# A change to a kernel

A Trainium2 kernel in raw Bass. Each change is traced through the code before it is run; then its result is given, and at the end why.

## The inputs

From the reference program:

~~~python
kernel_name = 'mk_decoder_preln_d1_seqx_r8_c416c8'
~~~

The reference program's inputs, by name, type and shape:

~~~text
x: float32 [64, 64, 128]
ctx_1024: float32 [64, 64, 128]
mask_BxSxS2_if1: int32 [64, 64, 64]
L0_attn_wq: float32 [128, 128]
L0_attn_bq: float32 [128]
L0_attn_wk: float32 [128, 128]
L0_attn_bk: float32 [128]
L0_attn_wv: float32 [128, 128]
L0_attn_bv: float32 [128]
L0_attn_wo: float32 [128, 128]
L0_attn_bo: float32 [128]
L0_xattn_qw: float32 [128, 128]
L0_xattn_qb: float32 [128]
L0_xattn_kw: float32 [128, 128]
L0_xattn_kb: float32 [128]
L0_xattn_vw: float32 [128, 128]
L0_xattn_vb: float32 [128]
L0_xattn_ow: float32 [128, 128]
L0_xattn_ob: float32 [128]
L0_ffn_centroids: float32 [8, 128]
L0_ffn_ln_g: float32 [8, 128]
L0_ffn_ln_b: float32 [8, 128]
L0_ffn_w1: float32 [8, 512, 128]
L0_ffn_b1: float32 [8, 512]
L0_ffn_w2: float32 [8, 128, 512]
L0_ffn_b2: float32 [8, 128]
~~~

## The kernel

This version passes the check below. Parts that the changes do not touch are left out, as marked.

~~~python
import concourse.bass as bass
from concourse import mybir
from contextlib import ExitStack
B, S, D, H = 64, 64, 128, 16
HD = D // H
E, F = 8, 512
P = 128
T = B * S
NT = T // P
CHUNK = 512
UNITS = CHUNK // P
SEQS = CHUNK // S
NCH = T // CHUNK
# ... lines 14 to 24 left out
CAP = T + P
SPARE = FT - NT
PADS = (E + SPARE) * P
WCOLS = F + F + FC + D
PH = 4
ITERS = NCH // 2
# ... lines 31 to 38 left out
def decoder_layer(nc, x, tok_ids, pad_ids, ctx_in, mask_q, mask_k, wts, bias_cols, bv_cols, bo_rows, consts, centro, ln_g, ln_b,
                  w1t, w2t, b1c, b2, out):
    f32, f16, bf16, i32 = mybir.dt.float32, mybir.dt.float16, mybir.dt.bfloat16, mybir.dt.int32
    ALU, ACT, AX = mybir.AluOpType, mybir.ActivationFunctionType, mybir.AxisListType
    es = ExitStack()
    with es:
# ... lines 45 to 48 left out
        xs_dram = nc.dram_tensor("sorted_in", (E * CAP + SPARE * P, D + 1), f32, kind="Internal").ap()
        ys_dram = nc.dram_tensor("results", (T + PADS, D), f32, kind="Internal").ap()
# ... lines 51 to 63 left out
        bor = sb("bor", [1, 2, D])
        bo_eff = sb("bo_eff", [P, 2, D])
# ... lines 66 to 71 left out
        xin = [sb(f"xin{i}", [P, UNITS, D]) for i in range(2)]
        cin = [sb(f"cin{i}", [P, UNITS, D]) for i in range(2)]
        x1 = [sb(f"x1_{i}", [P, UNITS, D]) for i in range(2)]
        xb = [sb(f"xb{i}", [P, UNITS, D]) for i in range(2)]
# ... lines 76 to 81 left out
        mraw = [sb(f"mraw{i}", [P, 2, UNITS, S], i32) for i in range(2)]
# ... lines 83 to 89 left out
        xn = sb("xn", [P, UNITS, D])
# ... lines 91 to 109 left out
        x2 = sb("x2", [P, NT, D])
        pads = sb("pads", [P, E + SPARE])
        toks = sb("toks", [P, NT])
        xhat = [sb(f"xhat{i}", [P, UNITS, D + 1]) for i in range(2)]
        ybuf = wpack[:, :, :].rearrange("p e c -> p (e c)")[:, 0:NT * D].rearrange("p (t d) -> p t d", d=D)
# ... lines 115 to 119 left out
        xl = late_sb(2, UNITS, D)
# ... lines 121 to 126 left out
        oh = sb("oh", [P, E, UNITS])
        inc = sb("inc", [P, E, UNITS])
        row = [sb(f"row{i}", [P, E, UNITS]) for i in range(4)]
        carry = sb("carry", [P, E])
        posf = sb("posf", [P, UNITS])
        pos = [sb(f"pos{i}", [P, UNITS], i32) for i in range(2)]
# ... lines 133 to 145 left out
        et = sb("et", [P, FT], i32)
        trow = sb("trow", [P, FT], i32)
        padrow = sb("padrow", [P, E], i32)
        padsrc = late_sb(0, E, D + 1)
        wb = [kbd_mem[i // 3][:, (i % 3) * 2 * WCOLS:(i % 3 + 1) * 2 * WCOLS].bitcast(f32) for i in range(4)] + [late_sb(2, WCOLS)]
        xt = [late_sb(0, D + 1) for i in range(RING)]
        xtT = [late_sb(1, P) for i in range(2)]
        hT = [late_sb(i, FC, P) for i in range(2)]
        yt = [late_sb(2, D + 1) for i in range(RING)]
# ... lines 155 to 163 left out
        spare, ln_own, ln_stats, rstd_own, rstd_ok = sem("spare"), sem("ln_own"), sem("ln_stats"), sem("rstd_own"), sem("rstd_ok")
        xn_ok, xb_ok = sem("xn_ok"), sem("xb_ok")
        p_mm, p_read = sem("p_mm"), [sem("p_read0"), sem("p_read1")]
        rope_ok, hi_ok, lo_ok = sem("rope_ok"), sem("hi_ok"), sem("lo_ok")
        kbd_ok = sem("kbd_ok")
        a_mm, mx_ok, b_mm, exp_ok, pv_mm = sem("a_mm"), sem("mx_ok"), sem("b_mm"), sem("exp_ok"), sem("pv_mm")
        rden_ok, on_ok, ot_mm, ot_ok, wo_mm, res_ok = (sem("rden_ok"), sem("on_ok"), sem("ot_mm"), sem("ot_ok"),
                                                       sem("wo_mm"), sem("res_ok"))
        b1_mm, b1_ok = sem("b1_mm"), sem("b1_ok")
        mv3_own, mv3_ok, r_own, r_ok = sem("mv3_own"), sem("mv3_ok"), sem("r_own"), sem("r_ok")
        xl_ok = sem("xl_ok")
        xhat_ok, base_ok = sem("xhat_ok"), sem("base_ok")
        table, route, amax_ok, sig_ok, oh_ok, rank_mm, rank_ok, et_ok = (sem("table"), sem("route"), sem("amax_ok"), sem("sig_ok"), sem("oh_ok"),
                                                                  sem("rank_mm"), sem("rank_ok"), sem("et_ok"))
        scattered, scaled = [sem("scattered0"), sem("scattered1")], sem("scaled")
        route2, pads_ok, pad_out, tok_ok, pos_seen = sem("route2"), sem("pads_ok"), sem("pad_out"), sem("tok_ok"), sem("pos_seen")
        wb_in = [sem(f"wb_in{r}") for r in range(RING)]
        xt_in = [sem(f"xt_in{r}") for r in range(RING)]
        yt_out = [sem(f"yt_out{r}") for r in range(RING)]
        xtT_mm, xtT_ok, h_mm, relu_act, relu_dve, y_mm, y_ok = (sem("xtT_mm"), sem("xtT_ok"), sem("h_mm"), sem("relu_act"),
                                                                sem("relu_dve"), sem("y_mm"), sem("y_ok"))
        yg_in = [sem(f"yg_in{c}") for c in range(NT // 4)]
        pad_in, yt_taken = sem("pad_in"), sem("yt_taken")
        out_ok, out_done = sem("out_ok"), sem("out_done")
        B1_COL = H * (HD + 1)
        wflat = wpack[:, :, :].rearrange("p e c -> p (e c)")
# ... lines 190 to 197 stand in the diff
        CROSS_ITEMS = [n for step in STEPS_CROSS for part in step for n in part]
        def items(k):
            return SELF_ITEMS if k % PH < 2 else CROSS_ITEMS
        def step_items(k, u, when):
            return (STEPS_SELF if k % PH < 2 else STEPS_CROSS)[u][when]
        BODY_USES = 2 * len(SELF_ITEMS) + 2 * len(CROSS_ITEMS)
        def pad_experts(engine, e0, e1):
            for e in range(e0, e1):
                first = engine.value_load(padrow[0:1, e:e + 1], min_val=e * CAP, max_val=e * CAP + T)
                engine.dma_start(xs_dram[bass.ds(first, P), :], padsrc[:, e, :]).then_inc(pad_out, 16)
        def finish_place(it, k, name):
            if isinstance(it, int) and it == ITERS - 1:
                return PH, {"L": "T", "A": "K", "R": "Kr"}[name] if k < PH else {"L": "Q", "A": "Qr", "R": "SK0"}[name]
            return k + 1, name
        def finished(it, k):
            return it * 2 + (k - 2)
        def place(k, item):
            return sum(len(items(j)) for j in range(k)) + items(k).index(item)
        def pbank(k, item):
            return place(k, item) % 2
        def written(it, k, item):
            return it * BODY_USES + (place(k, item) + 1)
        def earlier_read(it, k, item):
            return it * (BODY_USES // 2) + place(k, item) // 2
        def read_out(it, k, item):
            return it * (BODY_USES // 2) + (place(k, item) // 2 + 1)
        block = es.enter_context(nc.Block())
        @block.sync
        def _(sp):
            def load_x(row, k):
                sp.dma_start(xin[k % 2][:, :, :],
                             x[bass.ds(row, CHUNK), :].rearrange("(u p) d -> p u d", p=P)).then_inc(x_in[k % 2], 16)
            def load_ctx(row, k):
                sp.dma_start(cin[k % 2][:, :, :],
                             ctx_in[bass.ds(row, CHUNK), :].rearrange("(u p) d -> p u d", p=P)).then_inc(c_in[k % 2], 16)
            def load_masks(row, k):
                for side, m in enumerate((mask_q, mask_k)):
                    sp.dma_start(mraw[k % 2][:, side, :, :],
                                 m[bass.ds(row, CHUNK), :].rearrange("(u p) s -> p u s", p=P)).then_inc(m_in[k % 2], 16)
            sp.dma_start(cst[:, :], consts).then_inc(w_in, 16)
            load_x(0 * CHUNK, 0)
# ... lines 239 to 252 left out
            for e in range(E):
                sp.dma_start(wpack[:, e, F:2 * F].rearrange("p (c d) -> p c d", c=FC),
                             w2t[e, :, :].rearrange("(c p) d -> p c d", p=P)).then_inc(ffw_in, 16)
                sp.dma_start(wpack[:, e, 2 * F + FC:WCOLS], b2[e:e + 1, :].to_broadcast([P, D])).then_inc(ffw_in, 16)
            with sp.Fori(0, ITERS - 1) as it:
                for k in range(2):
                    row = ((it + 1) * 2 + k) * CHUNK
                    sp.wait_ge(xn_ok, it * PH + (k + 3))
                    load_x(row, k)
                    sp.wait_ge(p_mm, written(it, k + 2, "C"))
                    load_ctx(row, k + 2)
                    sp.wait_ge(madd_ok, it * 2 + (k + 1))
                    load_masks(row, k + 2)
# ... lines 266 to 272 left out
            def load_tile(tile, r):
                expert = sp.value_load(et[0:1, bass.ds(tile, 1)], min_val=0, max_val=E - 1)
                col = sp.snap(expert * WCOLS)
                sp.dma_start(wb[r][:, :], wflat[:, bass.ds(col, WCOLS)]).then_inc(wb_in[r], 16)
# ... lines 277 to 297 left out
        def _(pe):
            def item(it, k, name):
                if name in "LAR":
                    if k > PH - 1:
                        {"L": transpose_rows, "A": affinity, "R": ranks}[name](it, k - 1)
                    else:
                        pe.wait_ge(p_read[pbank(k, name)], earlier_read(it, k, name))
                        pe.sem_inc(p_read[pbank(k, name)], 1)
# ... lines 306 to 308 left out
                par, bk = k % 2, bankP[pbank(k, name)]
                if place(k, name) > 1 or k > 0:
                    pe.wait_ge(p_read[pbank(k, name)], earlier_read(it, k, name))
                self_attn = k % PH < 2
                src = xnT if self_attn else cxT
                if name == "T":
# ... lines 315 to 321 left out
                elif name[0] == "S":
                    part, g = "KQ".index(name[1]), int(name[2])
# ... lines 324 to 328 left out
                elif name in ("V0", "V1"):
                    for j in range(4):
                        seq = 4 * int(name[1]) + j
                        last = nc.tensor.matmul(bk[:, j * D:(j + 1) * D], src[:, seq, :, :].rearrange("p a s -> p (a s)"),
                                                w[:, WV if self_attn else XV, :], start=True, stop=True)
                else:
                    for n in {"K": ("T",) if self_attn else ("C",), "Q": () if self_attn else ("T",)}.get(name, ()):
                        pe.wait_ge(p_read[pbank(k, n)], read_out(it, k, n))
                    wi = {"Q": WQ, "Qr": WQR, "K": WK, "Kr": WKR}[name] if self_attn else {"Q": XQ, "K": XK}[name]
                    last = nc.tensor.matmul(bk[:, :].rearrange("p (b s) -> p b s", b=SEQS), w[:, wi, :], (xnT if name[0] == "Q" else src)[:, :, 0, :], start=True, stop=True)
                last.then_inc(p_mm, 1)
            UB = PH * UNITS
            def bank_for(it, k, name):
                kk, nm = finish_place(it, k, name)
                pe.wait_ge(p_read[pbank(kk, nm)], earlier_read(it, kk, nm))
                return bankP[pbank(kk, nm)]
            def transpose_rows(it, k):
                bk = bank_for(it, k, "L")
# ... lines 347 to 350 left out
            def affinity(it, k):
                bk = bank_for(it, k, "A")
                kl, nl = finish_place(it, k, "L")
                pe.wait_ge(p_read[pbank(kl, nl)], read_out(it, kl, nl))
# ... lines 355 to 357 left out
            def ranks(it, k):
                bk = bank_for(it, k, "R")
                pe.wait_ge(oh_ok, finished(it, k))
                ohf = oh[:, :, :].rearrange("p e t -> p (e t)")
                nc.tensor.matmul(bk[:, 0:E * UNITS], tri, ohf, start=True, stop=True)
                nc.tensor.matmul(bk[:, E * UNITS:2 * E * UNITS], ones[:, :], ohf, start=True, stop=True).then_inc(p_mm, 1)
            def scores(it, k, u):
# ... lines 365 to 369 left out
                if u == 0:
                    for name in ("SQ2", "SQ3"):
                        pe.wait_ge(p_read[pbank(k, name)], read_out(it, k, name))
                for h in range(2):
# ... lines 374 to 376 left out
                    if cross:
                        nc.tensor.matmul(bankA[h][:, :], idb[:, :], madd[par][:, 0, u, :].unsqueeze(1).broadcast_to([P, 8, S]),
# ... lines 379 to 387 left out
            def scores_t(it, k, u, b):
# ... lines 389 to 393 left out
                for pr in range(PAIRS):
                    for t in range(2):
                        nc.tensor.matmul(bankB[b][t * S:(t + 1) * S, pr * S:(pr + 1) * S],
                                         mx[u % 2][:, 2 * pr + t:2 * pr + t + 1].broadcast_to([P, S]),
# ... lines 398 to 402 left out
                if k % PH > 1:
                    last = nc.tensor.matmul(bankB[b][:, :], dupid[b][:, :, :].rearrange("p a s -> p (a s)"),
                                            madd[par][:, 1, u, :].unsqueeze(1).broadcast_to([P, PAIRS, S]),
                                            start=False, stop=True, skip_group_check=True)
                last.then_inc(b_mm, 1)
            def attend(it, k, u):
                par = k % 2
                if u % 2 == 0:
                    name = "V1" if u else "V0"
                    pe.wait_ge(p_read[pbank(k, name)], read_out(it, k, name))
# ... lines 413 to 431 left out
                    for c in range(FC):
                        last = nc.tensor.matmul(bankO[:, B1_COL + e * FC + c:B1_COL + e * FC + c + 1],
                                                w1raw[:, e, c * P:(c + 1) * P], lnb[:, e:e + 1], start=True, stop=True)
                last.then_inc(b1_mm, 1)
            pe.sem_inc(pv_mm, PV0)
            for s in (ot_mm, b_mm, h_mm):
                pe.sem_inc(s, START)
            pe.sem_inc(y_mm, Y0)
            pe.wait_ge(w_in, 80)
            pe.wait_ge(setup_dve, 8)
            for a in range(2):
                nc.tensor.matmul(bankY[:, a * P:(a + 1) * P], bvc[:, a:a + 1].broadcast_to([P, P]), w[:, WO if a == 0 else XO, :],
                                 start=True, stop=False)
                last = nc.tensor.matmul(bankY[:, a * P:(a + 1) * P], ones[0:1, :], bor[0:1, a, :], start=False, stop=True)
            last.then_inc(bo_mm, 1)
            for name in items(0)[:-1]:
                item(0, 0, name)
            scores(0, 0, 0)
            pe.wait_ge(bo_done, 1)
            hidden_bias(0, E // 2)
            def phase(it, k, last=False):
                for u in range(UNITS):
                    ahead = not last
                    scores_t(it, k, u, 0)
                    if k or u:
                        out_transpose(it, *((k, u - 1) if u else (k - 1, UNITS - 1)))
# ... lines 458 to 464 stand in the diff
                    if ahead or u < UNITS - 1:
# ... lines 466 to 475 stand in the diff
                    for name in step_items(k + 1, u, 2) if ahead else ():
                        item(it, k + 1, name)
            phase(0, 0)
            with pe.Fori(0, ITERS - 1) as it:
                for k in range(1, PH + 1):
                    phase(it, k)
            for k in range(1, PH):
                phase(ITERS - 1, k, k == PH - 1)
            out_transpose(ITERS - 1, PH - 1, UNITS - 1)
            out_project(ITERS - 1, PH - 1, UNITS - 1)
            transpose_rows(ITERS - 1, PH)
            affinity(ITERS - 1, PH)
            ranks(ITERS - 1, PH)
            pe.wait_ge(on_ok, NT * 2 + START)
            hidden_bias(E // 2, E)
            pe.wait_ge(b1_ok, 1)
            def up_t(i, j):
                pe.wait_ge(xt_in[j % RING], i * (FU // RING * 16) + (j // RING + 1) * 16)
                pe.wait_ge(xtT_ok, i * FU + (j - 1 + XT0))
                nc.tensor.transpose(bankA[j % 2][:, 0:P], xt[j % RING][:, 0:D], ident).then_inc(xtT_mm, 1)
            def up(i, j):
                pe.wait_ge(xtT_ok, i * FU + (j + 1 + XT0))
                pe.wait_ge(wb_in[j % RING], i * (FU // RING * 16) + (j // RING + 1) * 16)
                pe.wait_ge(relu_act, i * FU + (j - 1 + RELU0))
                pe.wait_ge(relu_dve, i * FU + (j - 1 + Y0))
                for c in range(FC):
# ... lines 502 to 505 left out
            def down(i, j):
# ... lines 507 to 510 left out
                for c in range(FC):
                    last = nc.tensor.matmul(dst[:, 0:D], hT[j % 2][:, c, :], wb[j % RING][:, F + c * P:F + (c + 1) * P],
# ... lines 513 to 528 left out
        def _(act):
# ... lines 530 to 535 left out
            def copy_rows(it, k, name, dst):
                act.wait_ge(p_mm, written(it, k, name))
                nc.scalar.activation(dst[:, :, :, :], bankP[pbank(k, name)][:, :].rearrange("p (b s) -> p b s", b=SEQS)
                                     .unsqueeze(2).broadcast_to([P, SEQS, 2, S]), ACT.Copy).then_inc(p_read[pbank(k, name)], 1)
            def high(it, k, part):
# ... lines 541 to 544 left out
                else:
                    bk = bankP[pbank(k, name)]
# ... lines 547 to 550 left out
                    nc.scalar.activation(p32[part][:, :], bk[:, :], ACT.Identity, bias=bias).then_inc(p_read[pbank(k, name)], 1)
            def values(it, k, name):
                bk, j = bankP[pbank(k, name)], int(name[1])
# ... lines 554 to 560 left out
                ins.then_inc(p_read[pbank(k, name)], 1)
            def stack(it, k, name):
                bk, g = bankP[pbank(k, name)], int(name[2])
                act.wait_ge(p_mm, written(it, k, name))
                nc.scalar.activation((ks if name[1] == "K" else qs[k % 2])[:, g, :], bk[0:STK, :], ACT.Copy)\
                    .then_inc(p_read[pbank(k, name)], 1)
            def copy_rows_t(it, k):
                kk, nm = finish_place(it, k, "L")
                act.wait_ge(p_mm, written(it, kk, nm))
                nc.scalar.activation(xlT[:, :, :].rearrange("p a d -> p (a d)"), bankP[pbank(kk, nm)][:, :], ACT.Copy)\
                    .then_inc(p_read[pbank(kk, nm)], 1)
# ... lines 572 to 575 left out
            def prepare(it, k, names):
                for name in names:
                    if name == "T":
                        copy_rows(it, k, name, xnT)
                    elif name == "C":
                        copy_rows(it, k, name, cxT)
                    elif name in ("K", "Q"):
                        high(it, k, 0 if name == "K" else 1)
                    elif name in ("SK0", "SK1", "SK2", "SK3", "SQ0", "SQ1", "SQ2", "SQ3"):
                        stack(it, k, name)
                    elif name == "L" and k > PH - 1:
                        copy_rows_t(it, k - 1)
                    elif name in ("V0", "V1"):
                        values(it, k, name)
            act.wait_ge(bo_mm, 1)
            nc.scalar.activation(bo_eff[:, :, :].rearrange("p a d -> p (a d)"), bankY[:, 0:2 * P], ACT.Copy).then_inc(bo_done, 1)
            act.wait_ge(v9_ok, 1)
            prepare(0, 0, items(0)[:-1])
            def expert_rows(it, k):
                act.wait_ge(scattered[k - 3], it * (16 * UNITS) + 16)
                for u in range(UNITS):
                    ins = nc.scalar.activation(xhat[k - 3][:, u, 0:D], xl[:, u, :], ACT.Copy, scale=r2[:, u:u + 1])
                ins.then_inc(xhat_ok, 1)
            def phase(it, k, last=False):
                for u in range(UNITS):
                    ahead = not last
                    exps(it, k, u, 0)
                    if ahead and u == 2:
                        prepare(it, k + 1, ["K"])
# ... lines 605 to 611 stand in the diff
                    if k > 2 and u == 3:
                        expert_rows(it, k)
                    if ahead:
                        prepare(it, k + 1, [n for n in step_items(k + 1, u, 2) if n != "K"])
            phase(0, 0)
            with act.Fori(0, ITERS - 1) as it:
                for k in range(1, PH + 1):
                    phase(it, k)
            for k in range(1, PH):
                phase(ITERS - 1, k, k == PH - 1)
            copy_rows_t(ITERS - 1, PH)
            expert_rows(ITERS - 1, PH)
            act.wait_ge(amax_ok, NCH)
            nc.scalar.activation(alpha[:, :], amax[:, :], ACT.Exp, scale=-1.0).then_inc(sig_ok, 1)
            act.wait_ge(pads_ok, 1)
            act.wait_ge(tok_ok, 1)
            pad_experts(act, E // 2, E)
            for par in range(2):
                act.wait_ge(scattered[par], 16 + ITERS * 16 * UNITS)
            act.wait_ge(pad_out, 16 * E)
            act.wait_ge(et_ok, 1)
            def load_rows(tile, r):
                first = act.value_load(trow[0:1, bass.ds(tile, 1)], min_val=0, max_val=E * CAP + (SPARE - 1) * P)
                act.dma_start(xt[r][:, :], xs_dram[bass.ds(first, P), :]).then_inc(xt_in[r], 16)
            def copy_tile_t(i, j):
                act.wait_ge(xtT_mm, i * FU + (j + 1))
# ... lines 638 to 662 left out
        def _(dve):
# ... lines 664 to 676 left out
            nc.vector.tensor_copy(carry[:, :], cst[:, C_REGION:C_REGION + E])
            nc.vector.tensor_scalar(negid[:, :], ident, -1.0, None, ALU.mult).then_inc(setup_dve, 1)
# ... lines 679 to 706 left out
            def norm(it, k):
                if k > 0:
                    dve.wait_ge(p_mm, written(it, k - 1, "T"))
                dve.wait_ge(rstd_ok, it * PH + (k + 1))
                for u in range(UNITS):
                    ins = nc.vector.tensor_scalar(xn[:, u, :], rows(k, u), mv[:, u, 0:1], rstd[:, u:u + 1], ALU.subtract, ALU.mult)
                ins.then_inc(xn_ok, 1)
            def rotate(it, k, name):
                part = 0 if name[0] == "K" else 1
                if name in ("K", "Q") and k > 0:
# ... lines 717 to 719 left out
                bi = {"Q": 0, "Qr": 1, "K": 2, "Kr": 3}[name]
                col = C_SIN if rot else C_COS
                nc.vector.scalar_tensor_tensor(
                    (t_sin if rot else p32)[part][:, :].rearrange("p (b s) -> p b s", b=SEQS),
                    bankP[pbank(k, name)][:, :].rearrange("p (b s) -> p b s", b=SEQS), bcol[:, bi:bi + 1],
                    cst[:, col:col + S].unsqueeze(1).broadcast_to([P, SEQS, S]), ALU.add, ALU.mult).then_inc(p_read[pbank(k, name)], 1)
            def mask_terms(it, k):
                dve.wait_ge(m_in[k % 2], it * 32 + 32)
                dve.wait_ge(b_mm, it * 2 * UB + ((k - 1) * 2 * UNITS + START))
                nc.vector.tensor_scalar(madd[k % 2][:, :, :, :], mraw[k % 2][:, :, :, :], 0.0, MASKED, ALU.is_equal, ALU.mult)\
                    .then_inc(madd_ok, 1)
            def mask_keys(it, k, rest):
                if not rest:
                    for name in ("SK2", "SK3"):
                        dve.wait_ge(p_read[pbank(k, name)], read_out(it, k, name))
# ... lines 735 to 737 left out
                for s in range(GH):
                    ins = nc.vector.tensor_scalar(kbd[k % 2][:, :, seqs, s, :],
                                                  ks[:, :, :].rearrange("p g (b t) -> p g b t", b=SEQS)[:, :, seqs, :],
                                                  cst[0:STK, C_MASK + s:C_MASK + s + 1], None, ALU.mult)
                ins.then_inc(kbd_ok, 1)
            def maxima(it, k, u):
                if k > 0 or u > 0:
                    dve.wait_ge(b_mm, it * 2 * UB + (2 * (k * UNITS + u) - 2 + START))
                for h in range(2):
                    dve.wait_ge(a_mm, it * 2 * UB + (2 * (k * UNITS + u) + h + 1))
                    nc.vector.tensor_reduce(mx[u % 2][:, 8 * h:8 * h + 8], bankA[h][:, :].rearrange("p (h t) -> p h t", t=S),
                                            AX.X, ALU.max).then_inc(mx_ok, 1)
            def normalise(it, k, u):
# ... lines 751 to 755 left out
                nc.vector.tensor_tensor(on[:, :, :], o9[:, :, 0:HD], rden[:, :].unsqueeze(2).broadcast_to([P, H, HD]),
                                        ALU.mult).then_inc(on_ok, 1)
            def stack(it, k, name):
                bk, g = bankP[pbank(k, name)], int(name[2])
                dve.wait_ge(p_mm, written(it, k, name))
                nc.vector.tensor_copy((ks if name[1] == "K" else qs[k % 2])[:, g, :], bk[0:STK, :])\
                    .then_inc(p_read[pbank(k, name)], 1)
# ... lines 763 to 765 left out
            def residual(it, k, u):
# ... lines 767 to 771 left out
                else:
                    dst = x2[:, bass.ds(it * (2 * UNITS) + ((k % 2) * UNITS + u), 1), :].rearrange("p a d -> p (a d)")
                nc.vector.tensor_tensor(dst, bankY[:, P:2 * P], xb[k % 2][:, u, :], ALU.add).then_inc(res_ok, 1)
# ... lines 775 to 778 left out
            for name in ("K", "Kr", "Q", "Qr"):
# ... lines 780 to 783 left out
            def out_stats(it, k, u):
                dve.wait_ge(res_ok, it * UB + (k * UNITS + u + 1 + START))
                nc.vector.memset(scratch[:, 1:2], 0.0).then_inc(spare, 1)
                ins = nc.vector.bn_stats(stat3[:, u, :], x2[:, bass.ds(it * (2 * UNITS) + ((k % 2) * UNITS + u), 1), :]
# ... lines 788 to 796 left out
            def third_norm(it, k):
                dve.wait_ge(b1_mm, 1)
                dve.wait_ge(scaled, 1)
                dve.wait_ge(xhat_ok, finished(it, k) - 1 + START)
                dve.wait_ge(base_ok, finished(it, k) - 1 + START)
                dve.wait_ge(r_ok, finished(it, k))
                for u in range(UNITS):
                    ins = nc.vector.tensor_scalar(xl[:, u, :], x2[:, bass.ds(it * (2 * UNITS) + ((k - 3) * UNITS + u), 1), :]
                                                  .rearrange("p a d -> p (a d)"), mv3[:, u, 0:1], r1[:, u:u + 1],
                                                  ALU.subtract, ALU.mult)
                ins.then_inc(xl_ok, 1)
            STEPS_A, STEPS_R = 4, 7
            def first_expert(it, k):
                n = [0]
                def chained(ins):
                    n[0] += 1
                    ins.then_inc(route, 1)
                    dve.wait_ge(route, it * (2 * STEPS_A) + ((k - 3) * STEPS_A + n[0]))
                kk, nm = finish_place(it, k, "A")
                dve.wait_ge(p_mm, written(it, kk, nm))
                nc.vector.tensor_copy(aff[:, :, :], bankP[pbank(kk, nm)][:, 0:UNITS * E].rearrange("p (u e) -> p u e", e=E))\
                    .then_inc(p_read[pbank(kk, nm)], 1)
                dve.wait_ge(p_read[pbank(kk, nm)], read_out(it, kk, nm))
                chained(nc.vector.tensor_reduce(amaxc[:, :], aff[:, :, :], AX.X, ALU.max))
                chained(nc.vector.tensor_tensor(eq[:, :, :], aff[:, :, :], amaxc[:, :].unsqueeze(2).broadcast_to([P, UNITS, E]), ALU.is_ge))
                chained(nc.vector.tensor_tensor(eqr[:, :, :], eq[:, :, :],
                                                cst[:, C_RANK:C_RANK + E].unsqueeze(1).broadcast_to([P, UNITS, E]), ALU.mult))
                chained(nc.vector.tensor_reduce(sel[:, :], eqr[:, :, :], AX.X, ALU.max))
# ... lines 825 to 838 stand in the diff
                chained(nc.vector.tensor_tensor_scan(inc[:, :, :].rearrange("p e t -> p (e t)"), cst[:, C_SEG:C_SEG + E * UNITS],
# ... lines 840 to 854 stand in the diff
                else:
                    out_stats(it, pk, pu)
            def phase(it, k, last=False, more=True):
                for u in range(UNITS):
                    ahead = not last
                    pk, pu = (k, u - 1) if u else (k - 1, UNITS - 1)
                    if k or u:
                        copy_out_t(it, pk, pu)
                        if (k, u) == (2, 1):
                            for half in range(2):
                                dve.wait_ge(scattered[half], 16)
                        residual(it, pk, pu)
                    if ahead and u == 2 and (k + 1) % PH < 2:
                        rotate(it, k + 1, "Q")
                        rotate(it, k + 1, "Qr")
                    if ahead and u == UNITS - 1:
# ... lines 871 to 878 stand in the diff
                        moments(it, k + 1)
# ... lines 880 to 886 stand in the diff
                            norm(it, k + 1)
                        if u == 1 and (k + 1) % PH < 2:
                            rotate(it, k + 1, "K")
                            rotate(it, k + 1, "Kr")
                        if u == 1 and (k + 1) % PH > 1:
                            mask_terms(it, k + 1)
                        if u == 2 and (k + 2) % PH < 2 and more:
                            for v in range(UNITS):
# ... lines 895 to 902 stand in the diff
            with dve.Fori(0, ITERS - 1) as it:
                for k in range(1, PH + 1):
                    phase(it, k)
            for k in range(1, PH):
                phase(ITERS - 1, k, k == PH - 1, False)
            copy_out_t(ITERS - 1, PH - 1, UNITS - 1)
            residual(ITERS - 1, PH - 1, UNITS - 1)
            stats_unit(ITERS - 1, PH - 1, UNITS - 1)
# ... lines 911 to 917 stand in the diff
                ins.then_inc(table, 1)
                dve.wait_ge(table, step[0])
            nc.vector.tensor_copy(padrow[:, :], carry[:, :]).then_inc(pads_ok, 1)
            chained(nc.vector.tensor_tensor(count[:, :], carry[:, :], cst[:, C_REGION:C_REGION + E], ALU.subtract))
            chained(nc.vector.tensor_scalar(gt[:, :], cst[:, C_IOTA:C_IOTA + NT], float(P), None, ALU.mult))
            chained(nc.vector.tensor_tensor(gt2[:, :, :], count[:, :].unsqueeze(2).broadcast_to([P, E, NT]),
                                            gt[:, :].unsqueeze(1).broadcast_to([P, E, NT]), ALU.is_gt))
            chained(nc.vector.tensor_reduce(ntile[:, :], gt2[:, :, :], AX.X, ALU.add))
            chained(nc.vector.tensor_tensor_scan(tinc[:, :], ones[:, 0:E], ntile[:, :], 0.0, ALU.mult, ALU.add))
            chained(nc.vector.tensor_tensor(geq[:, :, :], cst[:, C_IOTA:C_IOTA + FT].unsqueeze(2).broadcast_to([P, FT, E]),
                                            tinc[:, :].unsqueeze(1).broadcast_to([P, FT, E]), ALU.is_ge))
            chained(nc.vector.tensor_reduce(etf[:, :], geq[:, :, :], AX.X, ALU.add))
            chained(nc.vector.tensor_scalar(etm[:, :], etf[:, :], float(E - 1), None, ALU.min))
            nc.vector.tensor_copy(et[:, :], etm[:, :])
            chained(nc.vector.tensor_scalar(delta[:, :], ntile[:, :], -float(P), float(CAP), ALU.mult, ALU.add))
            chained(nc.vector.tensor_tensor(gdel[:, :, :], geq[:, :, :], delta[:, :].unsqueeze(1).broadcast_to([P, FT, E]), ALU.mult))
            chained(nc.vector.tensor_reduce(trf[:, :], gdel[:, :, :], AX.X, ALU.add))
            chained(nc.vector.scalar_tensor_tensor(trf[:, :], cst[:, C_IOTA:C_IOTA + FT], float(P), trf[:, :], ALU.mult, ALU.add))
            nc.vector.tensor_copy(trow[:, :], trf[:, :]).then_inc(et_ok, 1)
            dve.wait_ge(b1_mm, 2)
            nc.vector.tensor_tensor(wpack[:, :, 2 * F:2 * F + FC], bankO[:, B1_COL:B1_COL + E * FC].rearrange("p (e c) -> p e c", e=E),
                                    b1raw[:, :, :], ALU.add).then_inc(b1_ok, 1)
            dve.wait_ge(sig_ok, 1)
            chained(nc.vector.tensor_scalar(amax[:, :], alpha[:, :], 1.0, None, ALU.add))
            chained(nc.vector.reciprocal(alpha[:, :], amax[:, :]))
            dve.sem_inc(relu_dve, Y0)
            dve.sem_inc(y_ok, Y0)
            def hidden(i, j):
                dve.wait_ge(h_mm, i * FU + (j + 1 + START))
                dve.wait_ge(y_mm, i * FU + (j - 1 + Y0))
                for c in range(2, FC):
                    ins = nc.vector.tensor_scalar(hT[j % 2][:, c, :], bankP[j % 2][:, (c - 2) * P:(c - 1) * P],
                                                  wb[j % RING][:, 2 * F + c:2 * F + c + 1], 0.0, ALU.add, ALU.max)
                ins.then_inc(relu_dve, 1)
            def result(i, j, reused=True):
# ... lines 953 to 956 left out
                nc.vector.tensor_tensor(yt[j % RING][:, 0:D], (bankO, bankY)[j % 2][:, 0:D], wb[j % RING][:, 2 * F + FC:WCOLS], ALU.add)
                nc.vector.tensor_copy(yt[j % RING][:, D:D + 1].bitcast(i32), xt[j % RING][:, D:D + 1].bitcast(i32)).then_inc(y_ok, 1)
# ... lines 959 to 969 left out
            for t in range(NT):
                dve.wait_ge(yg_in[t // 4], 16)
                nc.vector.scalar_tensor_tensor(x2[:, t, :], ybuf[:, t, :], alpha[:, t:t + 1], x2[:, t, :],
                                               ALU.mult, ALU.add).then_inc(out_ok, 1)
        @block.gpsimd
        def _(pool):
# ... lines 976 to 979 left out
            more = x2[:, :, :].rearrange("p t d -> p (t d)")[:, 0:(FT - NT) * (D + 1)].rearrange("p (t d) -> p t d", d=D + 1)
            pool.dma_start(pads[:, :].bitcast(i32), pad_ids).then_inc(pad_in, 16)
            pool.dma_start(toks[:, :].bitcast(i32), tok_ids).then_inc(pad_in, 16)
            nc.gpsimd.memset(more[:, :, 0:D], 0.0)
            pool.wait_ge(pad_in, 32)
            nc.gpsimd.tensor_copy(more[:, :, D:D + 1].rearrange("p t d -> p (t d)").bitcast(i32), pads[:, E:E + SPARE].bitcast(i32))\
                .then_inc(setup_pool, 1)
            pool.wait_ge(setup_pool, 1)
            for half in range(2):
                part = slice(half * SPARE // 2, (half + 1) * SPARE // 2)
                pool.dma_start(xs_dram[E * CAP + part.start * P:E * CAP + part.stop * P, :].rearrange("(u p) d -> p u d", p=P),
                               more[:, part, :]).then_inc(scattered[half], 16)
            def rows(k):
                return (xin if k % PH < 2 else x1)[k % 2]
            def prepare_rows(it, k):
# ... lines 995 to 997 left out
                nc.gpsimd.tensor_tensor(ve[:, :], mv[:, :, 1], eps_col[:, :], ALU.add).then_inc(rstd_own, 1)
# ... lines 999 to 1004 left out
                nc.gpsimd.tensor_tensor(xb[k % 2][:, :, :], rows(k)[:, :, :],
                                        bo_eff[:, (k % PH) // 2, :].unsqueeze(1).broadcast_to([P, UNITS, D]),
                                        ALU.add).then_inc(xb_ok, 1)
            def low(it, k, part):
                name = "KQ"[part]
                if k % PH < 2:
                    pool.wait_ge(p_read[pbank(k, name + "r")], read_out(it, k, name + "r"))
                    if k > 0:
                        pool.wait_ge(lo_ok, it * (PH * 2) + (k * 2 - 1 + part))
                    nc.gpsimd.tensor_tensor(p32[part][:, :], p32[part][:, :], t_sin[part][:, :], ALU.add).then_inc(rope_ok, 1)
                    pool.wait_ge(hi_ok, it * (PH * 2) + (k * 2 + part + 1))
                else:
                    pool.wait_ge(p_read[pbank(k, name)], read_out(it, k, name))
# ... lines 1018 to 1022 left out
            for e in range(E):
                last = nc.gpsimd.tensor_tensor(wpack[:, e, 0:F], w1raw[:, e, :], lng[:, e:e + 1].broadcast_to([P, F]), ALU.mult)
            last.then_inc(scaled, 1)
            def deviations(it, k):
                count = [(k - 3) * 5]
                def chained(ins):
                    count[0] += 1
                    ins.then_inc(r_own, 1)
                    pool.wait_ge(r_own, it * 10 + count[0])
                pool.wait_ge(mv3_ok, finished(it, k))
                chained(nc.gpsimd.tensor_tensor(rtmp[:, :], mv3[:, :, 1], eps_col[:, :], ALU.add))
                chained(nc.gpsimd.tensor_tensor(r1[:, :], rtmp[:, :], minus_half[:, :], ALU.pow))
                chained(nc.gpsimd.tensor_tensor(rtmp[:, :], r1[:, :], r1[:, :], ALU.mult))
                chained(nc.gpsimd.tensor_tensor(rtmp[:, :], rtmp[:, :], mv3[:, :, 1], ALU.mult))
                chained(nc.gpsimd.tensor_tensor(rtmp[:, :], rtmp[:, :], eps_col[:, :], ALU.add))
                pool.wait_ge(xhat_ok, finished(it, k) - 1 + START)
                nc.gpsimd.tensor_tensor(r2[:, :], rtmp[:, :], minus_half[:, :], ALU.pow).then_inc(r_ok, 1)
            def add_rows(it, k):
                pool.wait_ge(xl_ok, finished(it, k))
                part = x2[:, bass.ds(it * (2 * UNITS) + (k - 3) * UNITS, UNITS), :]
                nc.gpsimd.tensor_tensor(part, part, xl[:, :, :], ALU.add).then_inc(base_ok, 1)
            def scatter(it, k):
                pool.wait_ge(xhat_ok, finished(it, k) + START)
                nc.gpsimd.tensor_tensor(spare_pool[:, 0:1], eps_col[:, 0:1], eps_col[:, 0:1], ALU.add).then_inc(pos_seen, 1)
                pool.wait_ge(rank_ok, finished(it, k))
                nc.gpsimd.tensor_tensor(spare_pool[:, 1:2], eps_col[:, 0:1], eps_col[:, 0:1], ALU.add).then_inc(pos_seen, 1)
                for u in range(UNITS):
                    pool.indirect_dma_start(xs_dram, bass.IndirectOffsetOnAxis(ap=pos[k - 3][:, u:u + 1], axis=0),
                                            xhat[k - 3][:, u, :], None).then_inc(scattered[k - 3], 16)
# ... lines 1052 to 1066 left out
            with pool.Fori(0, ITERS - 1) as it:
                for k in range(1, PH + 1):
                    phase(it, k)
            for k in range(1, PH):
                phase(ITERS - 1, k, PH - 1 - k)
            deviations(ITERS - 1, PH)
            add_rows(ITERS - 1, PH)
            nc.gpsimd.memset(padsrc[:, :, 0:D], 0.0)
            nc.gpsimd.tensor_copy(padsrc[:, :, D:D + 1].rearrange("p t d -> p (t d)").bitcast(i32), pads[:, 0:E].bitcast(i32))\
                .then_inc(tok_ok, 1)
            scatter(ITERS - 1, PH)
            with pool.Fori(0, FT // FU) as i:
                for j in range(FU):
                    pool.wait_ge(y_ok, i * FU + (j + 1 + Y0))
                    nc.gpsimd.tensor_tensor(spare_pool[:, j:j + 1], eps_col[:, 0:1], eps_col[:, 0:1], ALU.add).then_inc(yt_taken, 1)
                    pool.indirect_dma_start(ys_dram, bass.IndirectOffsetOnAxis(ap=yt[j % RING][:, D:D + 1].bitcast(i32), axis=0),
                                            yt[j % RING][:, 0:D], None).then_inc(yt_out[j % RING], 16)
def kernel(**inputs):
# ... lines 1085 to 1087 left out
    a = {k: np.asarray(v) for k, v in inputs.items()}
    rot = np.arange(D).reshape(H, 2, HD // 2)[:, ::-1].reshape(D)
    wq, wk = a["L0_attn_wq"], a["L0_attn_wk"]
    wts = np.stack([m.T for m in (wq, wq[rot], wk, wk[rot], a["L0_attn_wv"], a["L0_attn_wo"],
# ... lines 1092 to 1101 left out
    consts[:, C_COS:C_COS + S] = np.tile(np.cos(emb).T, (H, 1))
    consts[:, C_SIN:C_SIN + S] = np.tile((np.sin(emb) * sign).T, (H, 1))
# ... lines 1104 to 1109 left out
    arrays = {
        "x": a["x"].reshape(T, D),
        "tok_ids": np.arange(T, dtype=np.int32).reshape(NT, P).T,
        "pad_ids": T + np.arange(PADS, dtype=np.int32).reshape(-1, P).T,
        "ctx": a["ctx_1024"].reshape(T, D),
        "mask_q": a["mask_BxSxS2_if1"].reshape(T, S), "mask_k": a["mask_BxSxS2_if1"].transpose(0, 2, 1).reshape(T, S), "wts": wts, "bias_cols": bias_cols,
        "bv_cols": np.stack([a["L0_attn_bv"], a["L0_xattn_vb"]], axis=1),
        "bo_rows": np.stack([a["L0_attn_bo"], a["L0_xattn_ob"]])[None],
        "consts": consts, "centro": a["L0_ffn_centroids"].T, "ln_g": a["L0_ffn_ln_g"].T, "ln_b": a["L0_ffn_ln_b"].T,
# ... lines 1119 to 1123 left out
    for name, value in arrays.items():
        feed[f"in_{name}"] = np.ascontiguousarray(value)
        args.append(nc.dram_tensor(f"in_{name}", value.shape, mybir.dt.from_np(value.dtype), kind="ExternalInput").ap())
    out = nc.dram_tensor("out", (T, D), mybir.dt.float32, kind="ExternalOutput").ap()
    decoder_layer(nc, *args, out)
    r = run_bass_kernel_spmd(nc, [feed], core_ids=[0])
    return r.results[0]["out"].reshape(B, S, D)
~~~

## The check

Each version is built for the chip and then run in the instruction-level simulator with its race detector on. The run must end, and the outputs must be finite and agree with the reference within bounds. A version can fail by a data race, a semaphore race, a deadlock, NaN or inf, wrong values, a read of memory that it has not written, or a refusal by the build. The simulator fills memory that was never written with NaN and refuses most reads of bytes that still belong to an earlier tile. The race detector takes semaphore waits and drains, with what follows from them, as order. Queue order serves between TensorE's matmuls and transposes, except in the row-tile case below; on another engine it does not order a compute instruction's write after an earlier compute instruction's read, whatever the distance. It also counts as data races, when nothing orders them, two engines on one PSUM bank and 32-partition quadrant, reads included; two matmuls from different row tiles of one tiling mode into one bank and quadrant; and two Pool instructions in which different Q7 cores both read or both write the same 16 partitions, the cores being counted from each operand's start partition. A wait on an engine's compute instruction covers its earlier compute instructions. Most reads of SBUF or PSUM bytes last written under another tensor's name are refused, padding included.

## Change 1, to the kernel above

~~~diff
--- before.py
+++ after.py
@@ -190,8 +190,8 @@
         START = 1
         EXP0, PV0 = 2, 4
         XT0, RELU0, Y0 = 2, 2, 4
-        STEPS_SELF = [[[], [], []], [[], ["T"], ["K", "Kr"]], [["Q", "Qr"], [], ["SK0", "SK1", "SK2", "SK3"]],
-                      [["SQ0", "SQ1", "SQ2", "SQ3", "L"], ["A"], ["V0", "R"]], [["V1"]]]
+        STEPS_SELF = [[[], [], []], [[], ["T"], ["K", "Kr"]], [["L", "Q", "Qr"], ["A"], ["SK0", "SK1", "SK2", "SK3", "R"]],
+                      [["SQ0", "SQ1", "SQ2", "SQ3"], [], ["V0"]], [["V1"]]]
         STEPS_CROSS = [[[], [], []], [[], ["C", "T"], ["K"]], [["Q"], [], ["SK0", "SK1", "SK2", "SK3"]],
                        [["SQ0", "SQ1", "SQ2", "SQ3"], [], ["V0"]], [["V1"]]]
         SELF_ITEMS = [n for step in STEPS_SELF for part in step for n in part]
@@ -458,7 +458,7 @@
                     scores_t(it, k, u, 1)
                     if k or u:
                         out_project(it, *((k, u - 1) if u else (k - 1, UNITS - 1)))
-                    if last and u == 3:
+                    if last and u == 2:
                         transpose_rows(it, k)
                     for name in step_items(k + 1, u, 0) if ahead else ():
                         item(it, k + 1, name)
@@ -466,10 +466,10 @@
                         scores(it, k + (u + 1) // UNITS, (u + 1) % UNITS)
                     for name in step_items(k + 1, u, 1) if ahead else ():
                         item(it, k + 1, name)
-                    if last and u == 3:
+                    if last and u == 2:
                         affinity(it, k)
                     attend(it, k, u)
-                    if last and u == 3:
+                    if last and u == 2:
                         ranks(it, k)
                     if u == 0:
                         item(it, k, "V1")
@@ -605,7 +605,7 @@
                     exps(it, k, u, 1)
                     if u == 0:
                         values(it, k, "V1")
-                    if last and u == 3:
+                    if last and u == 2:
                         copy_rows_t(it, k)
                     if ahead:
                         prepare(it, k + 1, step_items(k + 1, u, 0) + step_items(k + 1, u, 1))
@@ -825,14 +825,26 @@
                 nc.vector.tensor_tensor(oh[:, :, :], sel[:, :].unsqueeze(1).broadcast_to([P, E, UNITS]),
                                         cst[:, C_RANK:C_RANK + E].unsqueeze(2).broadcast_to([P, E, UNITS]), ALU.is_equal).then_inc(oh_ok, 1)
                 nc.vector.tensor_copy(amax[:, bass.ds(it * (2 * UNITS) + (k - 3) * UNITS, UNITS)], amaxc[:, :]).then_inc(amax_ok, 1)
-            def positions(it, k):
-                n = [0]
+            def positions(it, k, begin):
+                n = [0 if begin else 2]
                 def chained(ins):
                     n[0] += 1
                     ins.then_inc(route2, 1)
                     dve.wait_ge(route2, it * (2 * STEPS_R) + ((k - 3) * STEPS_R + n[0]))
                 kk, nm = finish_place(it, k, "R")
                 bk = bankP[pbank(kk, nm)]
+                if not begin:
+                    dve.wait_ge(p_read[pbank(kk, nm)], read_out(it, kk, nm))
+                    chained(nc.vector.tensor_tensor(row[2][:, :, :], row[1][:, :, :],
+                                                    carry[:, :].unsqueeze(2).broadcast_to([P, E, UNITS]), ALU.add))
+                    chained(nc.vector.tensor_tensor(carry[:, :], carry[:, :], inc[:, :, UNITS - 1], ALU.add))
+                    chained(nc.vector.tensor_tensor(row[3][:, :, :], row[2][:, :, :], oh[:, :, :], ALU.mult))
+                    chained(nc.vector.tensor_reduce(posf[:, :], row[3][:, :, :].rearrange("p e t -> p t e"), AX.X, ALU.add))
+                    dve.wait_ge(scattered[k - 3], it * (16 * UNITS) + 16)
+                    chained(nc.vector.tensor_copy(xhat[k - 3][:, :, D:D + 1].rearrange("p t d -> p (t d)").bitcast(i32),
+                                                  toks[:, bass.ds(it * (2 * UNITS) + (k - 3) * UNITS, UNITS)].bitcast(i32)))
+                    nc.vector.tensor_copy(pos[k - 3][:, :], posf[:, :]).then_inc(rank_ok, 1)
+                    return
                 flat = [r[:, :, :].rearrange("p e t -> p (e t)") for r in row]
                 pre, tot = bk[:, 0:E * UNITS], bk[:, E * UNITS:2 * E * UNITS]
                 dve.wait_ge(p_mm, written(it, kk, nm))
@@ -840,15 +852,6 @@
                                                      tot, 0.0, ALU.mult, ALU.add))
                 chained(nc.vector.tensor_tensor(flat[0], inc[:, :, :].rearrange("p e t -> p (e t)"), tot, ALU.subtract))
                 nc.vector.tensor_tensor(flat[1], flat[0], pre, ALU.add).then_inc(p_read[pbank(kk, nm)], 1)
-                dve.wait_ge(p_read[pbank(kk, nm)], read_out(it, kk, nm))
-                chained(nc.vector.tensor_tensor(row[2][:, :, :], row[1][:, :, :], carry[:, :].unsqueeze(2).broadcast_to([P, E, UNITS]), ALU.add))
-                chained(nc.vector.tensor_tensor(carry[:, :], carry[:, :], inc[:, :, UNITS - 1], ALU.add))
-                chained(nc.vector.tensor_tensor(row[3][:, :, :], row[2][:, :, :], oh[:, :, :], ALU.mult))
-                chained(nc.vector.tensor_reduce(posf[:, :], row[3][:, :, :].rearrange("p e t -> p t e"), AX.X, ALU.add))
-                dve.wait_ge(scattered[k - 3], it * (16 * UNITS) + 16)
-                chained(nc.vector.tensor_copy(xhat[k - 3][:, :, D:D + 1].rearrange("p t d -> p (t d)").bitcast(i32),
-                                              toks[:, bass.ds(it * (2 * UNITS) + (k - 3) * UNITS, UNITS)].bitcast(i32)))
-                nc.vector.tensor_copy(pos[k - 3][:, :], posf[:, :]).then_inc(rank_ok, 1)
             def stats_unit(it, pk, pu):
                 if pk % PH < 2:
                     row_stats(it, pk + 2, pu)
@@ -871,8 +874,10 @@
                         mask_keys(it, k + 1, False)
                     if ahead or u < UNITS - 1:
                         maxima(it, k + (u + 1) // UNITS, (u + 1) % UNITS)
+                    if k > 2 and u == 2:
+                        first_expert(it, k)
                     if k > 2 and u == 3:
-                        first_expert(it, k)
+                        positions(it, k, False)
                     if k or u:
                         stats_unit(it, pk, pu)
                     if ahead and u == 0:
@@ -880,7 +885,7 @@
                     normalise(it, k, u)
                     if k > 2 and u == 0:
                         out_moments(it, k)
-                    if k > 2 and u == 2:
+                    if k > 2 and u == 1:
                         third_norm(it, k)
                     if ahead:
                         if u == 0:
@@ -895,8 +900,8 @@
                                 row_stats(it, k + 2, v)
                         if u == UNITS - 1:
                             mask_keys(it, k + 1, True)
-                    if k > 2 and u == 3:
-                        positions(it, k)
+                    if k > 2 and u == 2:
+                        positions(it, k, True)
             for u in range(UNITS):
                 row_stats(0, 1, u)
             phase(0, 0)
@@ -911,7 +916,8 @@
             out_moments(ITERS - 1, PH)
             third_norm(ITERS - 1, PH)
             first_expert(ITERS - 1, PH)
-            positions(ITERS - 1, PH)
+            positions(ITERS - 1, PH, True)
+            positions(ITERS - 1, PH, False)
             step = [0]
             def chained(ins):
                 step[0] += 1
~~~

### Trace

1. The diff, hunk by hunk.
 - `STEPS_SELF`: L moves ahead of Q, A after Qr, R after SK3. This alters every `place`, hence `pbank` and the counts on `p_mm` and `p_read`.
 - PE: in the last phase, transpose, affinity and ranks move from u=3 to u=2 (banks P, `xl`, `oh`).
 - ACT: the last phase's `copy_rows_t` moves to u=2.
 - DVE: `positions` splits in two (`inc`, `row`, `carry`, `posf`, `pos`, `route2`, `rank_ok`).
 - DVE: `first_expert` moves to u=2, the second half of `positions` stands at u=3, `third_norm` moves to u=1, and the first half runs at the end of u=2.
 - Tail: both halves are called in turn.

2. Places in a self phase.
 - Before: T0 K1 Kr2 Q3 Qr4 SK0-3 5..8, SQ0-3 9..12, L13 A14 V0 15 R16 V1 17.
 - After: T0 K1 Kr2 L3 Q4 Qr5 A6 SK0-3 7..10, R11, SQ0-3 12..15, V0 16, V1 17.
 - A self phase still has 18 items and a cross phase 14. `BODY_USES` stays 64, so 32 uses fall on each bank per body.
 - The PE issues part 0, then part 1, then part 2, with V1 in the next phase. Issue order equals place order.

3. Does the new order stall the loop body? Take k=3 with items of k=4.
 - L is at place 67, bank 1. It waits for 33 reads beyond the base, the last being K at 65, which `rotate` gives at u=1.
 - Q is at 68, bank 0, and needs 34 reads, the last being Kr at 66. Qr is at 69, bank 1, and needs L's read by ACT.
 - At u=2 DVE calls `rotate` for Q and Qr before `first_expert`. ACT takes L first in `prepare`.
 - A is at 70, bank 0, after Q's read. DVE reads A in `first_expert` after `maxima`, whose scores the PE issues before A.
 - R is at 75, bank 1, and needs `oh_ok` from `first_expert`. DVE reads R at the end of u=2, and SQ1 at 77 waits for that read. The printed lines run forward.

4. Do the split `positions` counts agree with `STEPS_R = 7`? The first half chains two instructions, n=1 and 2. The second starts at 2 and chains five: sum, carry, product, reduce and token copy, so n=3..7. `row[1]` carries the `p_read` increment, and the second half waits `read_out(it, kk, nm)` before using it. That line orders the split; the counts agree.

5. Can `third_norm` at u=1 overwrite `xl` too soon? It waits `xhat_ok` and `base_ok` for the previous set, so ACT's and Pool's reads are over. ACT issues `copy_rows_t` before `expert_rows`, and the copy waits for the PE transposes through `p_mm`. That covers the PE reads too. The wait on `r_ok` depends on where Pool calls `deviations` in its phase, lines 1052 to 1066, which are left out; no verdict is drawn from them.

6. The last iteration does not use places L, A and R for finishing. `finish_place` substitutes names there: T, K, Kr for `k < PH`, and Q, Qr, SK0 for `k` = PH. With T=4096, NCH=8 and ITERS=4, `it`=3 and the base of `p_mm` is 3*64=192. `place(4, ...)` starts at 18+18+14+14=64.
 - Before: T64 K65 Kr66 Q67 Qr68 SK0 69, six consecutive places.
 - After: T64 K65 Kr66 Q68 Qr69 SK0 71. Places 67 and 70 belong to L and A, which nobody issues in the tail.

7. Last phase, k=3, u=2. V1 (place 63) is issued at u=0, so `p_mm` reaches 192+64=256 before finishing.
 - `transpose_rows` uses T on bank 0, waits for reads 96+32, and brings `p_mm` to 257. ACT waits `written(3, 4, "T")`=192+65=257, which is met.
 - `affinity` uses K on bank 1 and gives 258. DVE waits 258, which is met.
 - `ranks` uses Kr on bank 0 and gives 259. The first half of `positions` waits 259, which is met. Bank 0 then has 96+34=130 reads and bank 1 has 96+33=129.

8. Tail, k=4: does the substitution count still hold?
 - `transpose_rows(ITERS - 1, PH)` calls `bank_for` with Q: bank 68 % 2 = 0, wait `p_read[0]` >= 96+34=130, which is met. Its single use of `p_mm` brings 260. Lines 347-350 are left out, but the former Q wait, 192+67+1=260, fixes that one increment.
 - ACT in `copy_rows_t(ITERS - 1, PH)` waits `act.wait_ge(p_mm, written(it, kk, nm))`, now 192+68+1=261. The value stands at 260.

9. Can a later PE instruction supply the missing increment? Next is `affinity(ITERS - 1, PH)`.
 - `bank_for` on Qr: bank 1, wait `p_read[1]` >= 96+69//2=130. Only 129 reads exist there (K at place 65 was the last), and no tail code reads bank 1 before this. The PE already stops here.
 - Even past it, `pe.wait_ge(p_read[pbank(kl, nl)], read_out(it, kl, nl))` wants 96+35=131 on bank 0. That needs ACT's copy, which is itself waiting for 261.
 - DVE's `first_expert` waits for `p_mm` >= 192+70=262, so it cannot add a read either.
 - No dummy `item` call for L or A is issued in the tail; only `item` contains the `pe.sem_inc` for skipped uses.

10. Does another fault certainly come first? The step 3 order, the step 4 counts and the bank alternation up to place 66 hold in printed lines. The moved DVE blocks keep their `wait_ge` lines. No race was established. The tail stall is met on every schedule: PE waits for a 130th read of bank 1, ACT for `p_mm` 261, DVE for 262. The forecast is a hang in the closing code after the last phase, caused by place numbers for Q, Qr and SK0 that no longer follow Kr directly.

Verdict before the run: it deadlocks (chance of passing: 3 in 100).

### Result

The version deadlocked.

~~~text
DeadlockException: Deadlock detected!
simulate(): machine quiescent with 25 timeline(s) still parked — deadlock:
  core 0 I-154: parked on SemWait { wait: SyncWait { sync_type: semaphore, id: 163, ant_name: Some("pads_ok"), wait_mode: sem_ge_imm, wait_value: Some(1), wait_reg: None }, receive_overhead_ns: 0 }
  core 0 I-4247: parked on SemWait { wait: SyncWait { sync_type: semaphore, id: 126, ant_name: Some("p_read1"), wait_mode: sem_ge_imm, wait_value: Some(130), wait_reg: None }, receive_overhead_ns: 12 }
  core 0 I-5371: parked on SemWait { wait: SyncWait { sync_type: semaphore, id: 124, ant_name: Some("p_mm"), wait_mode: sem_ge_imm, wait_value: Some(261), wait_reg: None }, receive_overhead_ns: 8 }
  core 0 I-7228: parked on SemWait { wait: SyncWait { sync_type: semaphore, id: 124, ant_name: Some("p_mm"), wait_mode: sem_ge_imm, wait_value: Some(262), wait_reg: None }, receive_overhead_ns: 7 }
[cut]
~~~

## Trying a fix

Steps 8 and 9 found it: in the cut list I-4247 waits `p_read1` 130, I-5371 `p_mm` 261, I-7228 `p_mm` 262; `pads_ok` follows. `finish_place` needs consecutive tail places. Naming them L, Q, Qr restores 67, 68, 69 without dummy uses.

~~~diff
--- before.py
+++ after.py
@@ -208,5 +208,5 @@
         def finish_place(it, k, name):
             if isinstance(it, int) and it == ITERS - 1:
-                return PH, {"L": "T", "A": "K", "R": "Kr"}[name] if k < PH else {"L": "Q", "A": "Qr", "R": "SK0"}[name]
+                return PH, {"L": "T", "A": "K", "R": "Kr"}[name] if k < PH else {"L": "L", "A": "Q", "R": "Qr"}[name]
             return k + 1, name
         def finished(it, k):
~~~

The tail transpose waits for 129 reads on bank 1 and yields `p_mm` 260; affinity waits for 130 on each bank and yields 261; ranks waits for 130 on bank 1 and yields 262. Each matches its reader, and places and banks equal those of the passing kernel. The remaining risk is a race from the moved DVE blocks or the left-out Pool phase that the hang hid; their printed waits make that unlikely. Chance of passing: 88 in 100.

The patched version passed the check.

The run confirms the cure: with the moved blocks kept, the closing code ends and no race shows; the patched version was not run on a chip. The patch adds no wait and gives up nothing of the change. Unused uses issued by the PE for L and A in the tail could also fill the gap, at the cost of more synchronisation; this was not run. The forecast's risk from the left-out Pool phase, a guess, did not appear.

## Why change 1 failed

A borrowed place is sound only if all earlier places of the body have been issued or skipped with their increments. This is the code's own counting in `written` and `earlier_read`. Before the change, Q, Qr and SK0 directly followed Kr in `STEPS_SELF`, which protected the tail. The Trainium skill's page on debugging hangs names unsatisfiable semaphore waits as a cause of hangs, so a chip would hang too (not run).

The trace in hindsight. Steps 6, 8 and 9 decided it and hold: the gap at place 67 and the waits that nothing left in the program can meet. Step 8 infers the single `p_mm` increment of `transpose_rows` from the former Q count because its lines are left out; the patched version's pass agrees with it. The fix counts a single increment for `affinity` in the same way, as lines 355 to 357 are left out too. Step 5 leaves `r_ok` open, as Pool's phase is not printed. The patched version keeps the moved blocks and passes the check, which settles that doubt and the loop order of step 3 for the simulator. Step 1 is false where it says that the reorder alters every `place`: by the lists of step 2, T, K, Kr and V1 keep theirs, and the cross items keep theirs because both phase lengths stay the same.

To carry over. When a list that fixes place numbers is reordered, recompute every table that borrows those places by name, and follow the semaphore totals through the final iteration and tail, where places that the PE never issues get no increments.
